# Five-layer gated graph network on layer-normalised node features with masked residual

A Trainium2 kernel in raw Bass, and a series of changes to it. Each change is traced through the code, then its result is given.

The kernel works on 16 pairs of graphs in groups of four; each group runs five layers, so 80 steps, and the middle of every group is a `Fori` loop. Each pair is first prepared in stages: moments on vector, reciprocal root and shift on pool, a relu on scalar, then a split of the state into fp16 high and low halves in `hN` and `hT`. In a step the tensor engine aggregates the next pair, if one follows, over its adjacency tile and forms the gate products in PSUM, scalar applies sigmoid and tanh, and vector and pool combine them into the new `h`. Each engine runs its own `step` function over `STRETCHES`, and counting semaphores order all traffic between engines, with counts that are constants in the setup and are otherwise computed from the step, pair or group. Finished pairs are transposed, masked, added to `xs` and stored from the two `y` buffers.

## The reference

~~~python
import numpy as np
import jax
import jax.numpy as jnp
def _softmax(x, axis=-1):
    return jax.nn.softmax(x, axis=axis)
def _gelu(x):
    return jax.nn.gelu(x, approximate=True)
def _silu(x):
    return jax.nn.silu(x)
def _sigmoid(x):
    return jax.nn.sigmoid(x)
def _layernorm(x, axis=-1, eps=1e-05):
    m = jnp.mean(x, axis=axis, keepdims=True)
    v = jnp.var(x, axis=axis, keepdims=True)
    return (x - m) / jnp.sqrt(v + eps)
def _scatter_add(tgt, idx, src, axis=0):
    return tgt.at[idx].add(src)
def _segment_sum(src, seg, n):
    return jax.ops.segment_sum(src, seg, n)
kernel_name = 'mk_adj_preln_d1_adj_r2_8ef8c2'
def setup_inputs(seed: int=0):
    np.random.seed(seed)
    _w = jnp.asarray
    def _rec_inputs():
        import jax
        import jax.numpy as jnp
        _gk = jax.random.key(seed)
        x = 7.22e-05 + 1 * jax.random.normal(jax.random.fold_in(_gk, 1), (32, 256, 128), jnp.float32)
        _a = jax.random.bernoulli(jax.random.fold_in(_gk, 2), 0.0078125, (32, 256, 256))
        _af = _a.astype(jnp.float32)
        adj = _af
        _nm = jnp.ones((32, 256), dtype=bool)
        nodemask = jnp.where(_nm, 1.0, 0.0).astype(jnp.float32)
        return (x, adj, nodemask)
    x, adj, nodemask = _rec_inputs()
    def _L0_gnn_setup():
        import jax, jax.numpy as jnp
        import numpy as np
        B, N, D, C, L = (64, 256, 128, 128, 5)
        EDGE_P = 0.02
        def _gru_cell(m, h, w_ih, w_hh, b_ih, b_hh):
            gi = m @ w_ih.T + b_ih
            gh = h @ w_hh.T + b_hh
            i_r, i_z, i_n = jnp.split(gi, 3, axis=-1)
            h_r, h_z, h_n = jnp.split(gh, 3, axis=-1)
            r = jax.nn.sigmoid(i_r + h_r)
            z = jax.nn.sigmoid(i_z + h_z)
            n = jnp.tanh(i_n + r * h_n)
            return (1.0 - z) * n + z * h
        key = jax.random.key(seed)
        ks = jax.random.split(key, 8)
        x = jax.random.normal(ks[0], (B, N, D), dtype=jnp.float32)
        adj = (jax.random.uniform(ks[1], (B, N, N)) < EDGE_P).astype(jnp.float32)
        mask = jnp.ones((B, N), dtype=jnp.float32)
        s = 1.0 / np.sqrt(C).astype(np.float32)
        weight = jax.random.uniform(ks[2], (L, C, C), minval=-s, maxval=s, dtype=jnp.float32)
        w_ih = jax.random.uniform(ks[3], (3 * C, C), minval=-s, maxval=s, dtype=jnp.float32)
        w_hh = jax.random.uniform(ks[4], (3 * C, C), minval=-s, maxval=s, dtype=jnp.float32)
        b_ih = jax.random.uniform(ks[5], (3 * C,), minval=-s, maxval=s, dtype=jnp.float32)
        b_hh = jax.random.uniform(ks[6], (3 * C,), minval=-s, maxval=s, dtype=jnp.float32)
        return dict(x=x, adj=adj, mask=mask, weight=weight, w_ih=w_ih, w_hh=w_hh, b_ih=b_ih, b_hh=b_hh)
    _L0_gnn_all = _L0_gnn_setup()
    _L0_gnn_in = {k: v for k, v in _L0_gnn_all.items() if k in ('weight', 'w_ih', 'w_hh', 'b_ih', 'b_hh')}
    del _L0_gnn_all
    return {'x': x, 'adj': adj, 'nodemask': nodemask, 'L0_gnn_weight': _L0_gnn_in['weight'], 'L0_gnn_w_ih': _L0_gnn_in['w_ih'], 'L0_gnn_w_hh': _L0_gnn_in['w_hh'], 'L0_gnn_b_ih': _L0_gnn_in['b_ih'], 'L0_gnn_b_hh': _L0_gnn_in['b_hh']}
def reference(x, adj, nodemask, L0_gnn_weight, L0_gnn_w_ih, L0_gnn_w_hh, L0_gnn_b_ih, L0_gnn_b_hh):
    import jax
    import jax.numpy as jnp
    def _L0_gnn_ref(x, adj, mask, weight, w_ih, w_hh, b_ih, b_hh):
        import jax, jax.numpy as jnp
        import numpy as np
        B, N, D, C, L = (64, 256, 128, 128, 5)
        EDGE_P = 0.02
        def _gru_cell(m, h, w_ih, w_hh, b_ih, b_hh):
            gi = m @ w_ih.T + b_ih
            gh = h @ w_hh.T + b_hh
            i_r, i_z, i_n = jnp.split(gi, 3, axis=-1)
            h_r, h_z, h_n = jnp.split(gh, 3, axis=-1)
            r = jax.nn.sigmoid(i_r + h_r)
            z = jax.nn.sigmoid(i_z + h_z)
            n = jnp.tanh(i_n + r * h_n)
            return (1.0 - z) * n + z * h
        A = (adj != 0).astype(x.dtype)
        h = x
        for l in range(weight.shape[0]):
            m = jnp.einsum('bnd,de->bne', h, weight[l])
            agg = jnp.einsum('bij,bid->bjd', A, m)
            h = _gru_cell(agg, h, w_ih, w_hh, b_ih, b_hh)
        return h * mask[..., None]
    h = jnp.maximum(_layernorm(x, axis=-1), 0.0)
    x = x + _L0_gnn_ref(h, adj, nodemask, L0_gnn_weight, L0_gnn_w_ih, L0_gnn_w_hh, L0_gnn_b_ih, L0_gnn_b_hh)
    return x
_drawn_inputs = setup_inputs
def setup_inputs(seed=0):
    import zlib
    import numpy as np
    out = dict(_drawn_inputs(seed))
    spreads = {}
    factors = {}
    for name, (base, spread) in spreads.items():
        noise = np.random.default_rng([zlib.crc32(name.encode()), seed]).standard_normal(out[name].shape)
        drawn = base * np.exp(spread * noise) if base else spread * noise
        out[name] = jnp.asarray(drawn.astype(out[name].dtype))
    for name, factor in factors.items():
        out[name] = (out[name] * factor).astype(out[name].dtype)
    return out
~~~

## The kernel

This version passes the check below.

~~~python
from contextlib import ExitStack
import concourse.bass as bass
from concourse import mybir
FP32 = mybir.dt.float32
FP16 = mybir.dt.float16
I32 = mybir.dt.int32
ALU = mybir.AluOpType
ACT = mybir.ActivationFunctionType
AX = mybir.AxisListType
B, N, D, L = 32, 256, 128, 5
G3 = 3 * D
PAIRS = B // 2
COLS = 2 * N
LOG_PAIRS = PAIRS.bit_length() - 1
CH = COLS // 128
STEPS = L * PAIRS
GP = 4
LOG_GP = GP.bit_length() - 1
GSTEPS = L * GP
GLAST = GSTEPS - GP
PREP = 4
STRETCHES = [(False, -PREP, 0)]
for _g in range(0, STEPS, GSTEPS):
    STRETCHES += [(False, _g, _g + GP), (True, _g + GP, _g + GLAST), (False, _g + GLAST, _g + GSTEPS)]
STRETCHES += [(False, STEPS, STEPS + 3)]
EPS = 1e-5
S_H = 256.0
S_A = 1.0 / 16.0
S_AGG = S_H * S_A
S_V = 2.0 ** 14
def gnn_program(nc, x, adj, nodemask, weight, w_ih, w_hh, b_ih, b_hh, out):
    x_v = x.rearrange("(t b) (k q) d -> t q (b k) d", b=2, q=128)
    adj_v = adj.rearrange("(t b) (k q) j -> t q (b k) j", b=2, q=128)
    out_v = out.rearrange("(t b) (k q) d -> t q (b k) d", b=2, q=128)
    mask_v = nodemask.rearrange("b (k q) -> (b k) q", q=128)
    ctx = ExitStack()
    with ctx:
        def sb(name, shape, dt):
            return ctx.enter_context(nc.sbuf_tensor(name, shape, dt))
        def pb(name, shape, dt=FP32):
            return ctx.enter_context(nc.psum_tensor(name, shape, dt))
        def sem(name):
            return ctx.enter_context(nc.semaphore(name))
        xs = sb("xs", [128, PAIRS, CH, D], FP32)
        h = sb("h", [128, PAIRS, COLS], FP32)
        hT = sb("hT", [128, PAIRS, 2, COLS], FP16)
        hN = sb("hN", [128, PAIRS, 2, CH, D], FP16)
        A = sb("A", [128, PAIRS, CH, N], FP16)
        VT = sb("VT", [128, L, 2, G3], FP16)
        WT = sb("WT", [128, 2, G3], FP16)
        ident = sb("ident", [128, 128], FP32)
        ones_row = sb("ones_row", [1, 128], FP32)
        minus_half = sb("minus_half", [128, CH], FP32)
        rows = sb("rows", [70, 128], FP32)
        mask_t = sb("mask_t", [128, 2 * B], FP32)
        bias = sb("bias", [128, 6], FP32)
        bias_r = sb("bias_r", [128, 1], FP32)
        bias_z = sb("bias_z", [128, 1], FP32)
        bias_hn = sb("bias_hn", [128, 1], FP32)
        w_max = sb("w_max", [128, 3], FP32)
        warm = sb("warm", [1, 1], FP32)
        top = sb("top", [1, 8], FP32)
        scales = sb("scales", [128, 3], FP32)
        adj_in = [sb(f"adj_in{i}", [128, CH, N], FP32) for i in range(2)]
        stats = [sb(f"stats{i}", [128, CH, 6], FP32) for i in range(2)]
        moments = [sb(f"moments{i}", [128, CH, 2], FP32) for i in range(2)]
        var_s = [sb(f"var_s{i}", [128, CH], FP32) for i in range(2)]
        minus_mean = [sb(f"minus_mean{i}", [128, CH], FP32) for i in range(2)]
        rstd = [sb(f"rstd{i}", [128, CH], FP32) for i in range(2)]
        shift = [sb(f"shift{i}", [128, CH], FP32) for i in range(2)]
        h0 = [sb(f"h0{i}", [128, CH, D], FP32) for i in range(2)]
        agg = [sb(f"agg{i}", [128, 2, COLS], FP16) for i in range(2)]
        ru = [sb(f"ru{i}", [128, COLS], FP32) for i in range(2)]
        z = [sb(f"z{i}", [128, COLS], FP32) for i in range(2)]
        n = [sb(f"n{i}", [128, COLS], FP32) for i in range(2)]
        zh = [sb(f"zh{i}", [128, COLS], FP32) for i in range(2)]
        raw = h[:, GP:PAIRS, :].rearrange("p a c -> p (a c)")
        w_raw = raw[:, 0:L * D].rearrange("p (l e) -> p l e", l=L)
        ih_raw = raw[:, 640:1024].rearrange("p (g e) -> p g e", g=3)
        hh_raw = raw[:, 1024:1408].rearrange("p (g e) -> p g e", g=3)
        ihT = raw[:, 1408:1792]
        wlT = raw[:, 1792:2432].rearrange("p (l d) -> p l d", l=L)
        y = [adj_in[1][:, 2 * i:2 * i + 2, :].rearrange("p a c -> p (a c)") for i in range(2)]
        p_r = pb("p_r", [128, COLS])
        p_z = pb("p_z", [128, COLS])
        p_in = pb("p_in", [128, COLS])
        p_hn = pb("p_hn", [128, COLS])
        p_agg = [pb(f"p_agg{i}", [128, COLS]) for i in range(2)]
        p_y = pb("p_y", [128, COLS])
        p_s = pb("p_s", [128, COLS])
        s_small_in = sem("small_in")
        s_w_in = [sem(f"w_in{i}") for i in range(3)]
        s_x_in = [sem(f"x_in{i}") for i in range(2)]
        s_adj_in = sem("adj_in_sem")
        s_out = [sem(f"out_sent{i}") for i in range(2)]
        s_pool_own = sem("pool_own")
        s_ident = sem("ident_ready")
        s_ones = sem("ones_ready")
        s_dve_own = sem("dve_own")
        s_pe_setup = sem("pe_setup")
        s_setup_used = sem("setup_used")
        s_whi = sem("weights_hi")
        s_weights = sem("weights_ready")
        s_scales = sem("scales_ready")
        s_bias = sem("bias_ready")
        s_stats_own = sem("stats_own")
        s_moments = sem("moments_ready")
        s_var = sem("var_ready")
        s_rstd = sem("rstd_ready")
        s_shift = sem("shift_ready")
        s_x0 = sem("h0_ready")
        s_h0hi = sem("h0_hi_ready")
        s_h0lo = sem("h0_lo_ready")
        s_ht0 = sem("hT0_ready")
        s_h0 = sem("h0_in_h")
        s_a = sem("a_ready")
        s_agg = sem("agg_done")
        s_agghi = sem("agg_hi_ready")
        s_agglo = sem("agg_lo_ready")
        s_pr = sem("p_r_done")
        s_pz = sem("p_z_done")
        s_pin = sem("p_in_done")
        s_r = sem("r_ready")
        s_z = sem("z_ready")
        s_t = sem("t_ready")
        s_u = sem("u_ready")
        s_n = sem("n_ready")
        s_v = sem("v_own")
        s_zh = sem("zh_ready")
        s_hnew = sem("h_new_ready")
        s_hi = sem("hi_ready")
        s_lo = sem("lo_ready")
        s_hn = [sem(f"hN_ready{i}") for i in range(2)]
        s_ty = sem("ty_done")
        s_ym = sem("y_masked")
        s_y = sem("y_ready")
        block = ctx.enter_context(nc.Block())
        OWN_MAX, OWN_TOP = 1, 8
        def wait(eng, s, count):
            if isinstance(count, int) and count <= 0:
                return
            eng.wait_ge(s, count)
        def group(k):
            return k // GSTEPS
        def slot(s, k):
            return (s & (GP - 1)) + GP * group(k)
        def half(s):
            return s >> 1
        def real(k):
            return 0 <= k < STEPS
        def inner(k):
            return real(k) and k % GSTEPS < GLAST
        def end(k):
            return real(k) and not inner(k)
        def inner_count(s, k):
            return s - GP * group(k)
        def end_count(s, k):
            return s - GLAST * (group(k) + 1)
        def first(k):
            return real(k) and k % GSTEPS < GP
        def prepared(s, k, stage):
            if -PREP + stage <= k < GP - PREP + stage:
                return s + PREP - stage, (k + PREP - stage) % 2
            start = GSTEPS * group(k) + GP
            if k >= 0 and start <= k < STEPS - GSTEPS and k % GP == stage:
                return ((s - start) >> LOG_GP) + GP * (group(k) + 1), 0
            return None
        def before(q):
            return q - 1 if isinstance(q, int) and q < GP else q
        def run(eng, step):
            for loop, a, b in STRETCHES:
                if loop:
                    with eng.Fori(a // GP, b // GP) as i:
                        for k in range(GP):
                            step(i * GP + k, a + k)
                else:
                    for s in range(a, b):
                        step(s, s)
        @block.sync
        def _(sp):
            def pair_of(q):
                return nc.s_assert_within(q, 0, PAIRS - 1, skip_runtime_bounds_check_because="the loops end there")
            def slot_of(s, k):
                if isinstance(s, int):
                    return slot(s, k)
                return pair_of(s - (s >> LOG_GP) * GP + GP * group(k))
            def to_nodes(pair):
                return sp.dma_start_transpose(hN[:, pair, :, :, :].rearrange("p t c d -> p (t c) d"),
                                              hT[:, pair, :, :].rearrange("p t c -> p (t c)"))
            def to_features(pair):
                return sp.dma_start_transpose(hT[:, pair, :, :].rearrange("p t (c q) -> p (t c) q", c=CH),
                                              hN[:, pair, :, :, :].rearrange("p t c d -> p (t c d)"))
            def load_adj(q, w):
                wait(sp, s_adj_in, 16 * q)
                wait(sp, s_a, before(q))
                sp.dma_start(adj_in[w][:, :, :], adj_v[pair_of(q)]).then_inc(s_adj_in, 16)
            def load_x(q):
                wait(sp, s_x_in[1], 16 * (q - 2))
                sp.dma_start(xs[:, pair_of(q), :, :], x_v[pair_of(q)]).then_inc(s_x_in[1], 16)
            def step(s, k):
                if k >= 0 and (p := prepared(s, k, 0)):
                    load_adj(*p)
                    if GP <= k < STEPS - GSTEPS - GP:
                        load_x(p[0] + 1)
                if p := prepared(s, k, 2):
                    q, _ = p
                    wait(sp, s_h0lo, q + 1)
                    wait(sp, s_ht0, 16 * q)
                    to_features(pair_of(q)).then_inc(s_ht0, 16)
                if inner(k - 1):
                    o, w = s - 1, (k - 1) % 2
                    wait(sp, s_lo, inner_count(o, k - 1) + 1)
                    wait(sp, s_hn[w], 16 * half(inner_count(o, k - 1)))
                    to_nodes(slot_of(o, k - 1)).then_inc(s_hn[w], 16)
                if -PREP + 1 < k < 0 and (p := prepared(s, k, 0)):
                    load_adj(*p)
                if k == 0:
                    load_x(GP)
                if end(k - 2):
                    o = s - 2
                    e = end_count(o, k - 2)
                    wait(sp, s_y, e + 1)
                    sp.dma_start(out_v[slot_of(o, k - 2)], y[k % 2].rearrange("p (c d) -> p c d", c=CH)
                                 ).then_inc(s_out[k % 2], 16)
            sp.dma_start(xs[:, 0, :, :], x_v[0]).then_inc(s_x_in[0], 16)
            sp.dma_start(w_raw, weight.rearrange("l d e -> d l e")).then_inc(s_w_in[2], 16)
            sp.dma_start(xs[:, 1, :, :], x_v[1]).then_inc(s_x_in[1], 16)
            load_adj(0, 0)
            sp.wait_ge(s_x_in[1], 16)
            sp.dma_start(xs[:, 2:GP, :, :].rearrange("q t c d -> q (t c) d"),
                         x_v[2:GP].rearrange("t q c d -> q (t c) d")).then_inc(s_x_in[1], 16)
            load_adj(1, 1)
            run(sp, step)
            for w in range(2):
                sp.wait_ge(s_out[w], 16 * (PAIRS // 2))
        @block.tensor
        def _(pe):
            def setup(k):
                if k == -PREP:
                    pe.wait_ge(s_ident, 1)
                    pe.wait_ge(s_w_in[0], 16)
                    for g in range(3):
                        t = nc.tensor.transpose(p_r[:, g * D:(g + 1) * D], ih_raw[:, g, :], ident[:, :])
                    t.then_inc(s_pe_setup, 1)
                    pe.wait_ge(s_w_in[2], 16)
                    for l in range(L):
                        bank = p_z if l < 4 else p_in
                        c = (l % 4) * D
                        t = nc.tensor.transpose(bank[:, c:c + D], w_raw[:, l, :], ident[:, :])
                    t.then_inc(s_pe_setup, 1)
                    pe.wait_ge(s_w_in[1], 16)
                    for g in range(3):
                        nc.tensor.transpose(p_hn[:, g * D:(g + 1) * D], hh_raw[:, g, :], ident[:, :])
                if k == -PREP + 1:
                    pe.wait_ge(s_dve_own, OWN_MAX)
                    for i in range(3):
                        t = nc.tensor.transpose(p_s[0:1, i * 128:(i + 1) * 128], w_max[:, i:i + 1], ident[:, :])
                    t.then_inc(s_pe_setup, 1)
                    pe.wait_ge(s_setup_used, 1)
                    for l, bank in ((0, p_agg[1]), (1, p_in)):
                        nc.tensor.matmul(bank[:, 0:G3], wlT[:, l, :], ihT[:, :], start=True, stop=True
                                         ).then_inc(s_pe_setup, 1)
                    pe.wait_ge(s_ones, 1)
                    pe.wait_ge(s_dve_own, OWN_TOP)
                    nc.tensor.matmul(p_s[:, 384:387], ones_row[0:1, :], top[0:1, 0:3], start=True, stop=True
                                     ).then_inc(s_pe_setup, 1)
                if k == -PREP + 2:
                    pe.wait_ge(s_small_in, 48)
                    pe.wait_ge(s_scales, 1)
                    nc.tensor.transpose(p_s[:, 0:70], rows[:, :], ident[0:70, 0:70]
                                        ).then_inc(s_pe_setup, 1)
                if 1 <= k < GP:
                    l = k + 1
                    wait(pe, s_weights, l)
                    wait(pe, s_bias, 1)
                    nc.tensor.matmul(p_s[:, 0:G3], wlT[:, l, :], ihT[:, :], start=True, stop=True
                                     ).then_inc(s_pe_setup, 1)
            def aggregate(s, k):
                if not real(k + 1):
                    return
                a, w = s + 1, (k + 1) % 2
                pair = slot(a, k + 1)
                if first(k + 1):
                    wait(pe, s_h0lo, pair + 1)
                    wait(pe, s_a, pair + 1)
                    if k + 1 == 1:
                        pe.wait_ge(s_weights, 1)
                else:
                    wait(pe, s_hn[w], 16 * (half(inner_count(a - GP, k + 1)) + 1))
                wait(pe, s_agglo, a - 1)
                for b in range(2):
                    for m in range(4):
                        hf, part = m // 2, m % 2
                        t = nc.tensor.matmul(p_agg[w][:, b * N:(b + 1) * N], hN[:, pair, part, 2 * b + hf, :],
                                             A[:, pair, 2 * b + hf, :], start=(m == 0), stop=(m == 3))
                t.then_inc(s_agg, 1)
            def step(s, k):
                if k < 0:
                    setup(k)
                if end(k - 2):
                    o = s - 2
                    e = end_count(o, k - 2)
                    wait(pe, s_hnew, o + 1)
                    wait(pe, s_ym, e)
                    for c in range(CH):
                        t = nc.tensor.transpose(p_y[:, c * 128:(c + 1) * 128],
                                                h[:, slot(o, k - 2), c * 128:(c + 1) * 128], ident[:, :])
                    t.then_inc(s_ty, 1)
                if k != 0:
                    aggregate(s, k)
                if real(k):
                    layer = (s - GSTEPS * group(k)) >> LOG_GP
                    pair = slot(s, k)
                    hi, lo = hT[:, pair, 0, :], hT[:, pair, 1, :]
                    ahi, alo = agg[k % 2][:, 0, :], agg[k % 2][:, 1, :]
                    def products(bank, gate, table, data, start, stop):
                        c = gate * D
                        nc.tensor.matmul(bank[:, :], table[:, 0, c:c + D], data[0], start=start, stop=False)
                        nc.tensor.matmul(bank[:, :], table[:, 0, c:c + D], data[1], start=False, stop=False)
                        return nc.tensor.matmul(bank[:, :], table[:, 1, c:c + D], data[0], start=False, stop=stop)
                    V = VT[:, layer, :, :]
                    if k == 0:
                        pe.wait_ge(s_weights, 1)
                    if k == GP:
                        pe.wait_ge(s_weights, L)
                    if first(k):
                        wait(pe, s_ht0, 16 * (pair + 1))
                    wait(pe, s_t, s)
                    products(p_hn, 2, WT, (hi, lo), True, True)
                    wait(pe, s_r, s)
                    products(p_r, 0, WT, (hi, lo), True, False)
                    wait(pe, s_agglo, s + 1)
                    products(p_r, 0, V, (ahi, alo), False, True).then_inc(s_pr, 1)
                    if k == 0:
                        aggregate(s, k)
                    wait(pe, s_z, s)
                    products(p_z, 1, WT, (hi, lo), True, False)
                    products(p_z, 1, V, (ahi, alo), False, True).then_inc(s_pz, 1)
                    setup(k)
                    if k == 0:
                        pe.wait_ge(s_weights, 2)
                    wait(pe, s_u, s)
                    products(p_in, 2, V, (ahi, alo), True, True).then_inc(s_pin, 1)
            run(pe, step)
        @block.scalar
        def _(act):
            def setup(k):
                if k == -PREP:
                    act.dma_start(ih_raw, w_ih.rearrange("(g f) e -> f g e", g=3)).then_inc(s_w_in[0], 16)
                    act.dma_start(hh_raw, w_hh.rearrange("(g f) e -> f g e", g=3)).then_inc(s_w_in[1], 16)
                    act.wait_ge(s_ones, 1)
                    nc.scalar.activation(warm[:, :], ones_row[0:1, 0:1], ACT.Sigmoid)
                    act.dma_start(rows[0:64, :], mask_v).then_inc(s_small_in, 16)
                    act.dma_start(rows[64:67, :], b_ih.rearrange("(g f) -> g f", g=3)).then_inc(s_small_in, 16)
                    act.dma_start(rows[67:70, :], b_hh.rearrange("(g f) -> g f", g=3)).then_inc(s_small_in, 16)
                    act.wait_ge(s_pe_setup, 1)
                    nc.scalar.activation(ihT[:, :], p_r[:, 0:G3], ACT.Copy)
                    act.wait_ge(s_pe_setup, 2)
                    nc.scalar.activation(wlT[:, 0:4, :].rearrange("p l d -> p (l d)"), p_z[:, :], ACT.Copy)
                    nc.scalar.activation(wlT[:, 4, :], p_in[:, 0:D], ACT.Copy).then_inc(s_setup_used, 1)
                if k == -PREP + 3:
                    act.wait_ge(s_scales, 1)
                    nc.scalar.activation(WT[:, 0, :], p_hn[:, 0:G3], ACT.Copy, scale=scales[:, 1:2])
                    act.wait_ge(s_pe_setup, 4)
                    nc.scalar.activation(VT[:, 0, 0, :], p_agg[1][:, 0:G3], ACT.Copy, scale=scales[:, 0:1]
                                         ).then_inc(s_whi, 1)
                if 1 <= k < GP:
                    l = k + 1
                    act.wait_ge(s_pe_setup, 6 + l)
                    nc.scalar.activation(VT[:, l, 0, :], p_s[:, 0:G3], ACT.Copy, scale=scales[:, 0:1]
                                         ).then_inc(s_whi, 1)
            def first_state(s, k, part):
                if p := prepared(s, k, 1):
                    q, w = p
                    if part == 0:
                        wait(act, s_shift, q + 1)
                        wait(act, s_h0lo, before(q))
                    for c in range(2 * part, 2 * part + 2):
                        t = nc.scalar.activation(h0[w][:, c, :], xs[:, q, c, :], ACT.Relu,
                                                 bias=shift[w][:, c:c + 1], scale=rstd[w][:, c:c + 1])
                    if part == 1:
                        t.then_inc(s_x0, 1)
            def step(s, k):
                if k < 0:
                    setup(k)
                if real(k - 1):
                    o = s - 1
                    wait(act, s_u, o + 1)
                    nc.scalar.activation(n[(k - 1) % 2][:, :], ru[(k - 1) % 2][:, :], ACT.Tanh,
                                         bias=bias[:, 2:3], scale=scales[:, 2:3]).then_inc(s_n, 1)
                if real(k + 1):
                    a, w = s + 1, (k + 1) % 2
                    wait(act, s_agg, a + 1)
                    wait(act, s_pin, a - 1)
                    nc.scalar.activation(agg[w][:, 0, :], p_agg[w][:, :], ACT.Copy).then_inc(s_agghi, 1)
                if p := prepared(s, k, 2):
                    q, w = p
                    wait(act, s_x0, q + 1)
                    nc.scalar.activation(hN[:, q, 0, :, :], h0[w][:, :, :], ACT.Copy).then_inc(s_h0hi, 1)
                first_state(s, k, 0)
                if k == -PREP + 3:
                    act.wait_ge(s_pe_setup, 5)
                    nc.scalar.activation(VT[:, 1, 0, :], p_in[:, 0:G3], ACT.Copy, scale=scales[:, 0:1]
                                         ).then_inc(s_whi, 1)
                if real(k):
                    if k == 0:
                        act.wait_ge(s_bias, 1)
                    wait(act, s_pr, s + 1)
                    wait(act, s_n, s - 1)
                    nc.scalar.activation(ru[k % 2][:, :], p_r[:, :], ACT.Sigmoid, bias=bias_r[:, :],
                                         scale=scales[:, 2:3]).then_inc(s_r, 1)
                if inner(k - 1):
                    o = s - 1
                    pair = slot(o, k - 1)
                    wait(act, s_hnew, o + 1)
                    nc.scalar.activation(hT[:, pair, 0, :], h[:, pair, :], ACT.Copy).then_inc(s_hi, 1)
                if real(k):
                    wait(act, s_pz, s + 1)
                    wait(act, s_hnew, s - 1)
                    nc.scalar.activation(z[k % 2][:, :], p_z[:, :], ACT.Sigmoid, bias=bias_z[:, :],
                                         scale=scales[:, 2:3]).then_inc(s_z, 1)
                if k >= 0:
                    setup(k)
                first_state(s, k, 1)
            run(act, step)
        @block.vector
        def _(dve):
            own = [0]
            def chained(ins):
                own[0] += 1
                ins.then_inc(s_dve_own, 1)
                dve.wait_ge(s_dve_own, own[0])
            def setup(k):
                if k == -PREP:
                    dve.wait_ge(s_w_in[0], 16)
                    nc.vector.tensor_reduce(w_max[:, 0:1], ih_raw, AX.XY, ALU.max, apply_absolute_value=True)
                    dve.wait_ge(s_w_in[2], 16)
                    nc.vector.tensor_reduce(w_max[:, 1:2], w_raw, AX.XY, ALU.max, apply_absolute_value=True)
                    dve.wait_ge(s_w_in[1], 16)
                    chained(nc.vector.tensor_reduce(w_max[:, 2:3], hh_raw, AX.XY, ALU.max, apply_absolute_value=True))
                    assert own[0] == OWN_MAX
                if k == -PREP + 1:
                    dve.wait_ge(s_pe_setup, 3)
                    chained(nc.vector.tensor_reduce(top[:, 4:7], p_s[0:1, 0:384].rearrange("p (i c) -> p i c", i=3),
                                                    AX.X, ALU.max))
                    chained(nc.vector.tensor_scalar(top[:, 4:5], top[:, 4:5], float(D), top[:, 5:6],
                                                    ALU.mult, ALU.mult))
                    chained(nc.vector.tensor_tensor(top[:, 3:4], top[:, 4:5], top[:, 6:7], ALU.max))
                    chained(nc.vector.tensor_scalar(top[:, 3:4].bitcast(I32), top[:, 3:4].bitcast(I32), 0x7F800000,
                                                    None, ALU.bitwise_and))
                    chained(nc.vector.tensor_scalar(top[:, 3:4], top[:, 3:4], 2.0 ** -60, 2.0 ** 100,
                                                    ALU.max, ALU.min))
                    chained(nc.vector.reciprocal(top[:, 7:8], top[:, 3:4]))
                    nc.vector.tensor_scalar(top[:, 2:3], top[:, 3:4], 1.0 / (S_V * S_AGG), None, ALU.mult)
                    nc.vector.tensor_scalar(top[:, 1:2], top[:, 7:8], S_V * S_AGG / S_H, None, ALU.mult)
                    chained(nc.vector.tensor_scalar(top[:, 0:1], top[:, 7:8], S_V, None, ALU.mult))
                    assert own[0] == OWN_TOP
                if k == 0:
                    dve.wait_ge(s_whi, 2)
                    nc.vector.scalar_tensor_tensor(VT[:, 1, 1, :], p_in[:, 0:G3], scales[:, 0:1], VT[:, 1, 0, :],
                                                   ALU.mult, ALU.subtract).then_inc(s_weights, 1)
                    dve.wait_ge(s_pe_setup, 7)
                    nc.vector.tensor_scalar(mask_t[:, :], p_s[:, 0:64], 1.0 / S_H, None, ALU.mult)
                    chained(nc.vector.tensor_copy(bias[:, :], p_s[:, 64:70]))
                    nc.vector.tensor_tensor(bias_r[:, :], bias[:, 0:1], bias[:, 3:4], ALU.add)
                    nc.vector.tensor_tensor(bias_z[:, :], bias[:, 1:2], bias[:, 4:5], ALU.add)
                    nc.vector.tensor_scalar(bias_hn[:, :], bias[:, 5:6], scales[:, 0:1], S_AGG, ALU.mult, ALU.mult
                                            ).then_inc(s_bias, 1)
                if 1 <= k < GP:
                    l = k + 1
                    dve.wait_ge(s_whi, 1 + l)
                    nc.vector.scalar_tensor_tensor(VT[:, l, 1, :], p_s[:, 0:G3], scales[:, 0:1], VT[:, l, 0, :],
                                                   ALU.mult, ALU.subtract).then_inc(s_weights, 1)
            def moments_of(s, k):
                if p := prepared(s, k, 0):
                    q, w = p
                    for c in range(CH):
                        t = nc.vector.bn_aggr(moments[w][:, c, :], stats[w][:, c, :])
                    t.then_inc(s_moments, 1)
                    wait(dve, s_moments, q + 1)
                    wait(dve, s_shift, before(q))
                    nc.vector.tensor_scalar(var_s[w][:, :], moments[w][:, :, 1], EPS, 1.0 / S_H ** 2,
                                            ALU.add, ALU.mult)
                    nc.vector.tensor_scalar(minus_mean[w][:, :], moments[w][:, :, 0], -1.0, None, ALU.mult
                                            ).then_inc(s_var, 1)
            def adjacency_tile(s, k):
                if p := prepared(s, k, 1 if k < GP else 2):
                    q, w = p
                    wait(dve, s_adj_in, 16 * (q + 1))
                    nc.vector.tensor_scalar(A[:, q, :, :], adj_in[w][:, :, :], 0.0, S_A,
                                            ALU.not_equal, ALU.mult).then_inc(s_a, 1)
            def step(s, k):
                if real(k - 1):
                    o, w = s - 1, (k - 1) % 2
                    wait(dve, s_pin, o + 1)
                    wait(dve, s_t, o + 1)
                    nc.vector.tensor_tensor(ru[w][:, :], ru[w][:, :], p_in[:, :], ALU.add).then_inc(s_u, 1)
                if k == -PREP + 3:
                    dve.wait_ge(s_whi, 1)
                    nc.vector.scalar_tensor_tensor(WT[:, 1, :], p_hn[:, 0:G3], scales[:, 1:2], WT[:, 0, :],
                                                   ALU.mult, ALU.subtract)
                    nc.vector.scalar_tensor_tensor(VT[:, 0, 1, :], p_agg[1][:, 0:G3], scales[:, 0:1], VT[:, 0, 0, :],
                                                   ALU.mult, ALU.subtract).then_inc(s_weights, 1)
                if p := prepared(s, k, 0):
                    q, w = p
                    if k == -PREP:
                        dve.wait_ge(s_x_in[0], 16)
                    else:
                        wait(dve, s_x_in[1], 16 * min(q, 2) if k <= 0 else 16 * (q - 1))
                    for c in range(CH):
                        t = nc.vector.bn_stats(stats[w][:, c, :], xs[:, q, c, :])
                    t.then_inc(s_stats_own, 1)
                    wait(dve, s_stats_own, q + 1)
                if k < 0:
                    moments_of(s, k)
                if end(k - 2):
                    o, w = s - 2, k % 2
                    e = end_count(o, k - 2)
                    wait(dve, s_ty, e + 1)
                    wait(dve, s_out[w], 16 * half(e))
                    nc.vector.tensor_tensor(y[w].rearrange("p (c d) -> p c d", c=CH),
                                            p_y[:, :].rearrange("p (c d) -> p c d", c=CH),
                                            mask_t[:, bass.ds(slot(o, k - 2) * CH, CH)].unsqueeze(2)
                                            .to_broadcast([128, CH, D]), ALU.mult).then_inc(s_ym, 1)
                if real(k - 1):
                    o, w = s - 1, (k - 1) % 2
                    wait(dve, s_n, o + 1)
                    nc.vector.scalar_tensor_tensor(n[w][:, :], z[w][:, :], 1.0, n[w][:, :],
                                                   ALU.subtract, ALU.mult).then_inc(s_v, 1)
                if k >= 0:
                    moments_of(s, k)
                if k <= 0:
                    setup(k)
                if k < 0:
                    adjacency_tile(s, k)
                if k == -PREP + 1:
                    dve.wait_ge(s_pe_setup, 6)
                    nc.vector.tensor_copy(scales[:, :], p_s[:, 384:387]).then_inc(s_scales, 1)
                if real(k + 1):
                    a, w = s + 1, (k + 1) % 2
                    wait(dve, s_agghi, a + 1)
                    nc.vector.tensor_tensor(agg[w][:, 1, :], p_agg[w][:, :], agg[w][:, 0, :], ALU.subtract
                                            ).then_inc(s_agglo, 1)
                if real(k - 1):
                    o, w = s - 1, (k - 1) % 2
                    wait(dve, s_v, o + 1)
                    wait(dve, s_zh, o + 1)
                    nc.vector.scalar_tensor_tensor(h[:, slot(o, k - 1), :], n[w][:, :], -S_H, zh[w][:, :],
                                                   ALU.mult, ALU.add).then_inc(s_hnew, 1)
                if real(k):
                    wait(dve, s_r, s + 1)
                    nc.vector.scalar_tensor_tensor(ru[k % 2][:, :], p_hn[:, :], bias_hn[:, :], ru[k % 2][:, :],
                                                   ALU.add, ALU.mult).then_inc(s_t, 1)
                if k > 0:
                    setup(k)
                if k >= 0:
                    adjacency_tile(s, k)
                if p := prepared(s, k, 3):
                    q, _ = p
                    wait(dve, s_ht0, 16 * (q + 1))
                    nc.vector.tensor_tensor(h[:, q, :], hT[:, q, 0, :], hT[:, q, 1, :], ALU.add).then_inc(s_h0, 1)
            nc.vector.memset(ones_row[:, :], 1.0).then_inc(s_ones, 1)
            run(dve, step)
        @block.gpsimd
        def _(pool):
            nc.gpsimd.memset(minus_half[:, :], -0.5)
            nc.gpsimd.memset(ident[:, :], 0.0).then_inc(s_pool_own, 1)
            pool.wait_ge(s_pool_own, 1)
            nc.gpsimd.affine_select(out=ident[:, :], in_=ident[:, :], compare_op=ALU.not_equal, fill=1.0, base=0,
                                    pattern=[[-1, 128]], channel_multiplier=1).then_inc(s_ident, 1)
            def step(s, k):
                if p := prepared(s, k, 2):
                    q, w = p
                    wait(pool, s_h0hi, q + 1)
                    nc.gpsimd.tensor_tensor(hN[:, q, 1, :, :], h0[w][:, :, :], hN[:, q, 0, :, :], ALU.subtract
                                            ).then_inc(s_h0lo, 1)
                if p := prepared(s, k, 0):
                    q, w = p
                    wait(pool, s_var, q + 1)
                    wait(pool, s_x0, before(q))
                    nc.gpsimd.tensor_tensor(rstd[w][:, :], var_s[w][:, :], minus_half[:, :], ALU.pow
                                            ).then_inc(s_rstd, 1)
                    wait(pool, s_rstd, q + 1)
                    nc.gpsimd.tensor_tensor(shift[w][:, :], minus_mean[w][:, :], rstd[w][:, :], ALU.mult
                                            ).then_inc(s_shift, 1)
                if end(k - 2):
                    o, w = s - 2, k % 2
                    wait(pool, s_ym, end_count(o, k - 2) + 1)
                    nc.gpsimd.tensor_tensor(y[w], y[w], xs[:, slot(o, k - 2), :, :].rearrange("p c d -> p (c d)"),
                                            ALU.add).then_inc(s_y, 1)
                if inner(k - 1):
                    o = s - 1
                    pair = slot(o, k - 1)
                    wait(pool, s_hi, inner_count(o, k - 1) + 1)
                    nc.gpsimd.tensor_tensor(hT[:, pair, 1, :], h[:, pair, :], hT[:, pair, 0, :], ALU.subtract
                                            ).then_inc(s_lo, 1)
                if real(k):
                    if first(k):
                        wait(pool, s_h0, slot(s, k) + 1)
                    wait(pool, s_z, s + 1)
                    wait(pool, s_hnew, s - 1)
                    nc.gpsimd.tensor_tensor(zh[k % 2][:, :], z[k % 2][:, :], h[:, slot(s, k), :], ALU.mult
                                            ).then_inc(s_zh, 1)
            run(pool, step)
_INS = ["x", "adj", "nodemask", "L0_gnn_weight", "L0_gnn_w_ih", "L0_gnn_w_hh", "L0_gnn_b_ih", "L0_gnn_b_hh"]
def kernel(**inputs):
    import numpy as _np
    import concourse.bacc as _bacc
    from concourse import mybir as _mybir
    from concourse.bass_utils import run_bass_kernel_spmd as _run
    nc = _bacc.Bacc("TRN2", target_bir_lowering=False, num_devices=1)
    arrays, args = {}, []
    for name in _INS:
        a = _np.ascontiguousarray(inputs[name])
        arrays[f"in_{name}"] = a
        args.append(nc.dram_tensor(f"in_{name}", a.shape, _mybir.dt.from_np(a.dtype), kind="ExternalInput").ap())
    args.append(nc.dram_tensor("out_0", (B, N, D), FP32, kind="ExternalOutput").ap())
    gnn_program(nc, *args)
    return _run(nc, [arrays], core_ids=[0]).results[0]["out_0"]
~~~

## The check

Each version is built for the chip and then run in the instruction-level simulator with its race detector on. The run must end, and the outputs must be finite and agree with the reference within bounds. A version can fail by a data race (a PSUM bank conflict among them), a semaphore race, a deadlock, NaN or inf, wrong values, a read of memory that it has not written, or a refusal by the build. The simulator fills memory that was never written with NaN and refuses most reads of bytes that still belong to an earlier tile.

## Change 1, to the kernel above

This one passes the check and is taken as given; some later changes start from it.

~~~diff
--- before.py
+++ after.py
@@ -569,11 +569,6 @@
             nc.gpsimd.affine_select(out=ident[:, :], in_=ident[:, :], compare_op=ALU.not_equal, fill=1.0, base=0,
                                     pattern=[[-1, 128]], channel_multiplier=1).then_inc(s_ident, 1)
             def step(s, k):
-                if p := prepared(s, k, 2):
-                    q, w = p
-                    wait(pool, s_h0hi, q + 1)
-                    nc.gpsimd.tensor_tensor(hN[:, q, 1, :, :], h0[w][:, :, :], hN[:, q, 0, :, :], ALU.subtract
-                                            ).then_inc(s_h0lo, 1)
                 if p := prepared(s, k, 0):
                     q, w = p
                     wait(pool, s_var, q + 1)
@@ -601,6 +596,11 @@
                     wait(pool, s_hnew, s - 1)
                     nc.gpsimd.tensor_tensor(zh[k % 2][:, :], z[k % 2][:, :], h[:, slot(s, k), :], ALU.mult
                                             ).then_inc(s_zh, 1)
+                if p := prepared(s, k, 1):
+                    q, w = p
+                    wait(pool, s_h0hi, q + 1)
+                    nc.gpsimd.tensor_tensor(hN[:, q, 1, :, :], h0[w][:, :, :], hN[:, q, 0, :, :], ALU.subtract
+                                            ).then_inc(s_h0lo, 1)
             run(pool, step)
 _INS = ["x", "adj", "nodemask", "L0_gnn_weight", "L0_gnn_w_ih", "L0_gnn_w_hh", "L0_gnn_b_ih", "L0_gnn_b_hh"]
 def kernel(**inputs):
~~~

## Change 2, on top of change 1

~~~diff
--- before.py
+++ after.py
@@ -18,7 +18,7 @@
 LOG_GP = GP.bit_length() - 1
 GSTEPS = L * GP
 GLAST = GSTEPS - GP
-PREP = 4
+PREP = 3
 STRETCHES = [(False, -PREP, 0)]
 for _g in range(0, STEPS, GSTEPS):
     STRETCHES += [(False, _g, _g + GP), (True, _g + GP, _g + GLAST), (False, _g + GLAST, _g + GSTEPS)]
@@ -198,10 +198,6 @@
                 wait(sp, s_x_in[1], 16 * (q - 2))
                 sp.dma_start(xs[:, pair_of(q), :, :], x_v[pair_of(q)]).then_inc(s_x_in[1], 16)
             def step(s, k):
-                if k >= 0 and (p := prepared(s, k, 0)):
-                    load_adj(*p)
-                    if GP <= k < STEPS - GSTEPS - GP:
-                        load_x(p[0] + 1)
                 if p := prepared(s, k, 2):
                     q, _ = p
                     wait(sp, s_h0lo, q + 1)
@@ -393,12 +389,7 @@
                     wait(act, s_agg, a + 1)
                     wait(act, s_pin, a - 1)
                     nc.scalar.activation(agg[w][:, 0, :], p_agg[w][:, :], ACT.Copy).then_inc(s_agghi, 1)
-                if p := prepared(s, k, 2):
-                    q, w = p
-                    wait(act, s_x0, q + 1)
-                    nc.scalar.activation(hN[:, q, 0, :, :], h0[w][:, :, :], ACT.Copy).then_inc(s_h0hi, 1)
-                first_state(s, k, 0)
-                if k == -PREP + 3:
+                if k == -PREP + 2:
                     act.wait_ge(s_pe_setup, 5)
                     nc.scalar.activation(VT[:, 1, 0, :], p_in[:, 0:G3], ACT.Copy, scale=scales[:, 0:1]
                                          ).then_inc(s_whi, 1)
@@ -414,6 +405,10 @@
                     pair = slot(o, k - 1)
                     wait(act, s_hnew, o + 1)
                     nc.scalar.activation(hT[:, pair, 0, :], h[:, pair, :], ACT.Copy).then_inc(s_hi, 1)
+                if p := prepared(s, k, 1):
+                    q, w = p
+                    wait(act, s_x0, q + 1)
+                    nc.scalar.activation(hN[:, q, 0, :, :], h0[w][:, :, :], ACT.Copy).then_inc(s_h0hi, 1)
                 if real(k):
                     wait(act, s_pz, s + 1)
                     wait(act, s_hnew, s - 1)
@@ -421,7 +416,14 @@
                                          scale=scales[:, 2:3]).then_inc(s_z, 1)
                 if k >= 0:
                     setup(k)
-                first_state(s, k, 1)
+                if p := prepared(s, k, 0):
+                    q, w = p
+                    wait(act, s_shift, q + 1)
+                    wait(act, s_h0lo, before(q))
+                    for c in range(CH):
+                        t = nc.scalar.activation(h0[w][:, c, :], xs[:, q, c, :], ACT.Relu,
+                                                 bias=shift[w][:, c:c + 1], scale=rstd[w][:, c:c + 1])
+                    t.then_inc(s_x0, 1)
             run(act, step)
         @block.vector
         def _(dve):
@@ -455,6 +457,12 @@
                     nc.vector.tensor_scalar(top[:, 1:2], top[:, 7:8], S_V * S_AGG / S_H, None, ALU.mult)
                     chained(nc.vector.tensor_scalar(top[:, 0:1], top[:, 7:8], S_V, None, ALU.mult))
                     assert own[0] == OWN_TOP
+                if k == -PREP + 2:
+                    dve.wait_ge(s_whi, 1)
+                    nc.vector.scalar_tensor_tensor(WT[:, 1, :], p_hn[:, 0:G3], scales[:, 1:2], WT[:, 0, :],
+                                                   ALU.mult, ALU.subtract)
+                    nc.vector.scalar_tensor_tensor(VT[:, 0, 1, :], p_agg[1][:, 0:G3], scales[:, 0:1], VT[:, 0, 0, :],
+                                                   ALU.mult, ALU.subtract).then_inc(s_weights, 1)
                 if k == 0:
                     dve.wait_ge(s_whi, 2)
                     nc.vector.scalar_tensor_tensor(VT[:, 1, 1, :], p_in[:, 0:G3], scales[:, 0:1], VT[:, 1, 0, :],
@@ -484,7 +492,7 @@
                     nc.vector.tensor_scalar(minus_mean[w][:, :], moments[w][:, :, 0], -1.0, None, ALU.mult
                                             ).then_inc(s_var, 1)
             def adjacency_tile(s, k):
-                if p := prepared(s, k, 1 if k < GP else 2):
+                if p := prepared(s, k, 1):
                     q, w = p
                     wait(dve, s_adj_in, 16 * (q + 1))
                     nc.vector.tensor_scalar(A[:, q, :, :], adj_in[w][:, :, :], 0.0, S_A,
@@ -495,12 +503,6 @@
                     wait(dve, s_pin, o + 1)
                     wait(dve, s_t, o + 1)
                     nc.vector.tensor_tensor(ru[w][:, :], ru[w][:, :], p_in[:, :], ALU.add).then_inc(s_u, 1)
-                if k == -PREP + 3:
-                    dve.wait_ge(s_whi, 1)
-                    nc.vector.scalar_tensor_tensor(WT[:, 1, :], p_hn[:, 0:G3], scales[:, 1:2], WT[:, 0, :],
-                                                   ALU.mult, ALU.subtract)
-                    nc.vector.scalar_tensor_tensor(VT[:, 0, 1, :], p_agg[1][:, 0:G3], scales[:, 0:1], VT[:, 0, 0, :],
-                                                   ALU.mult, ALU.subtract).then_inc(s_weights, 1)
                 if p := prepared(s, k, 0):
                     q, w = p
                     if k == -PREP:
@@ -569,6 +571,11 @@
             nc.gpsimd.affine_select(out=ident[:, :], in_=ident[:, :], compare_op=ALU.not_equal, fill=1.0, base=0,
                                     pattern=[[-1, 128]], channel_multiplier=1).then_inc(s_ident, 1)
             def step(s, k):
+                if p := prepared(s, k, 2):
+                    q, w = p
+                    wait(pool, s_h0hi, q + 1)
+                    nc.gpsimd.tensor_tensor(hN[:, q, 1, :, :], h0[w][:, :, :], hN[:, q, 0, :, :], ALU.subtract
+                                            ).then_inc(s_h0lo, 1)
                 if p := prepared(s, k, 0):
                     q, w = p
                     wait(pool, s_var, q + 1)
@@ -596,11 +603,6 @@
                     wait(pool, s_hnew, s - 1)
                     nc.gpsimd.tensor_tensor(zh[k % 2][:, :], z[k % 2][:, :], h[:, slot(s, k), :], ALU.mult
                                             ).then_inc(s_zh, 1)
-                if p := prepared(s, k, 1):
-                    q, w = p
-                    wait(pool, s_h0hi, q + 1)
-                    nc.gpsimd.tensor_tensor(hN[:, q, 1, :, :], h0[w][:, :, :], hN[:, q, 0, :, :], ALU.subtract
-                                            ).then_inc(s_h0lo, 1)
             run(pool, step)
 _INS = ["x", "adj", "nodemask", "L0_gnn_weight", "L0_gnn_w_ih", "L0_gnn_w_hh", "L0_gnn_b_ih", "L0_gnn_b_hh"]
 def kernel(**inputs):
~~~

This change sets `PREP` to 3, shifts the first-state work on scalar and pool, moves some weight setup, and removes one of the sync engine's load blocks. Two things are to be checked: whether `load_adj` and `load_x` are issued for every pair whose data vector awaits, and whether `WT[:, 0, :]` and `VT[:, 0, 0, :]` are written before vector's `s_whi` wait lets it read them.

The preamble issues `load_adj(0, 0)` and `load_adj(1, 1)`. With `PREP = 3`, the range `-PREP + 1 < k < 0` leaves k = -1, which loads pair 2. Stage 0 of pair 3 falls at k = 0, outside the range, so `s_adj_in` stops at 48 while vector asks for 64 in step 1. That is a fault, but it lies in step 1 of vector's queue.

Scalar writes `WT[:, 0, :]` and `VT[:, 0, 0, :]` under `if k == -PREP + 3`, now k = 0, where `setup` runs after both sigmoids. Its copy into `VT[:, 1, 0, :]` sits under `if k == -PREP + 2`, k = -1, and makes the first increment of `s_whi`. Vector's setup at k = -1 passes `dve.wait_ge(s_whi, 1)` on that increment and reads `WT[:, 0, :]` to form `WT[:, 1, :]`.

The write cannot come sooner. Before that write scalar's step 0 waits for `s_pr`, the tensor engine's step 0 waits for `s_weights` at 1, and vector raises that after this read. Vector therefore reads `WT` unwritten, two steps before the missing load matters.

Verdict: it reads memory that it has not written, or goes out of bounds.

Result: the version read memory that it had not written, or went out of bounds.

~~~text
RuntimeError: Attempt to read data for sbuf tensor WT (id: 12) accessed memory that's uninitialized
~~~

## Change 3, on top of change 1

~~~diff
--- before.py
+++ after.py
@@ -18,7 +18,7 @@
 LOG_GP = GP.bit_length() - 1
 GSTEPS = L * GP
 GLAST = GSTEPS - GP
-PREP = 4
+PREP = 3
 STRETCHES = [(False, -PREP, 0)]
 for _g in range(0, STEPS, GSTEPS):
     STRETCHES += [(False, _g, _g + GP), (True, _g + GP, _g + GLAST), (False, _g + GLAST, _g + GSTEPS)]
@@ -198,10 +198,6 @@
                 wait(sp, s_x_in[1], 16 * (q - 2))
                 sp.dma_start(xs[:, pair_of(q), :, :], x_v[pair_of(q)]).then_inc(s_x_in[1], 16)
             def step(s, k):
-                if k >= 0 and (p := prepared(s, k, 0)):
-                    load_adj(*p)
-                    if GP <= k < STEPS - GSTEPS - GP:
-                        load_x(p[0] + 1)
                 if p := prepared(s, k, 2):
                     q, _ = p
                     wait(sp, s_h0lo, q + 1)
@@ -212,10 +208,12 @@
                     wait(sp, s_lo, inner_count(o, k - 1) + 1)
                     wait(sp, s_hn[w], 16 * half(inner_count(o, k - 1)))
                     to_nodes(slot_of(o, k - 1)).then_inc(s_hn[w], 16)
-                if -PREP + 1 < k < 0 and (p := prepared(s, k, 0)):
-                    load_adj(*p)
                 if k == 0:
                     load_x(GP)
+                if k > -PREP + 1 and (p := prepared(s, k, 0)):
+                    load_adj(*p)
+                    if GP <= k < STEPS - GSTEPS - GP:
+                        load_x(p[0] + 1)
                 if end(k - 2):
                     o = s - 2
                     e = end_count(o, k - 2)
@@ -358,7 +356,7 @@
                     act.wait_ge(s_pe_setup, 2)
                     nc.scalar.activation(wlT[:, 0:4, :].rearrange("p l d -> p (l d)"), p_z[:, :], ACT.Copy)
                     nc.scalar.activation(wlT[:, 4, :], p_in[:, 0:D], ACT.Copy).then_inc(s_setup_used, 1)
-                if k == -PREP + 3:
+                if k == -PREP + 2:
                     act.wait_ge(s_scales, 1)
                     nc.scalar.activation(WT[:, 0, :], p_hn[:, 0:G3], ACT.Copy, scale=scales[:, 1:2])
                     act.wait_ge(s_pe_setup, 4)
@@ -393,12 +391,7 @@
                     wait(act, s_agg, a + 1)
                     wait(act, s_pin, a - 1)
                     nc.scalar.activation(agg[w][:, 0, :], p_agg[w][:, :], ACT.Copy).then_inc(s_agghi, 1)
-                if p := prepared(s, k, 2):
-                    q, w = p
-                    wait(act, s_x0, q + 1)
-                    nc.scalar.activation(hN[:, q, 0, :, :], h0[w][:, :, :], ACT.Copy).then_inc(s_h0hi, 1)
-                first_state(s, k, 0)
-                if k == -PREP + 3:
+                if k == -PREP + 2:
                     act.wait_ge(s_pe_setup, 5)
                     nc.scalar.activation(VT[:, 1, 0, :], p_in[:, 0:G3], ACT.Copy, scale=scales[:, 0:1]
                                          ).then_inc(s_whi, 1)
@@ -414,6 +407,10 @@
                     pair = slot(o, k - 1)
                     wait(act, s_hnew, o + 1)
                     nc.scalar.activation(hT[:, pair, 0, :], h[:, pair, :], ACT.Copy).then_inc(s_hi, 1)
+                if p := prepared(s, k, 1):
+                    q, w = p
+                    wait(act, s_x0, q + 1)
+                    nc.scalar.activation(hN[:, q, 0, :, :], h0[w][:, :, :], ACT.Copy).then_inc(s_h0hi, 1)
                 if real(k):
                     wait(act, s_pz, s + 1)
                     wait(act, s_hnew, s - 1)
@@ -421,7 +418,14 @@
                                          scale=scales[:, 2:3]).then_inc(s_z, 1)
                 if k >= 0:
                     setup(k)
-                first_state(s, k, 1)
+                if p := prepared(s, k, 0):
+                    q, w = p
+                    wait(act, s_shift, q + 1)
+                    wait(act, s_h0lo, before(q))
+                    for c in range(CH):
+                        t = nc.scalar.activation(h0[w][:, c, :], xs[:, q, c, :], ACT.Relu,
+                                                 bias=shift[w][:, c:c + 1], scale=rstd[w][:, c:c + 1])
+                    t.then_inc(s_x0, 1)
             run(act, step)
         @block.vector
         def _(dve):
@@ -455,6 +459,12 @@
                     nc.vector.tensor_scalar(top[:, 1:2], top[:, 7:8], S_V * S_AGG / S_H, None, ALU.mult)
                     chained(nc.vector.tensor_scalar(top[:, 0:1], top[:, 7:8], S_V, None, ALU.mult))
                     assert own[0] == OWN_TOP
+                if k == -PREP + 2:
+                    dve.wait_ge(s_whi, 1)
+                    nc.vector.scalar_tensor_tensor(WT[:, 1, :], p_hn[:, 0:G3], scales[:, 1:2], WT[:, 0, :],
+                                                   ALU.mult, ALU.subtract)
+                    nc.vector.scalar_tensor_tensor(VT[:, 0, 1, :], p_agg[1][:, 0:G3], scales[:, 0:1], VT[:, 0, 0, :],
+                                                   ALU.mult, ALU.subtract).then_inc(s_weights, 1)
                 if k == 0:
                     dve.wait_ge(s_whi, 2)
                     nc.vector.scalar_tensor_tensor(VT[:, 1, 1, :], p_in[:, 0:G3], scales[:, 0:1], VT[:, 1, 0, :],
@@ -484,7 +494,7 @@
                     nc.vector.tensor_scalar(minus_mean[w][:, :], moments[w][:, :, 0], -1.0, None, ALU.mult
                                             ).then_inc(s_var, 1)
             def adjacency_tile(s, k):
-                if p := prepared(s, k, 1 if k < GP else 2):
+                if p := prepared(s, k, 1):
                     q, w = p
                     wait(dve, s_adj_in, 16 * (q + 1))
                     nc.vector.tensor_scalar(A[:, q, :, :], adj_in[w][:, :, :], 0.0, S_A,
@@ -495,12 +505,6 @@
                     wait(dve, s_pin, o + 1)
                     wait(dve, s_t, o + 1)
                     nc.vector.tensor_tensor(ru[w][:, :], ru[w][:, :], p_in[:, :], ALU.add).then_inc(s_u, 1)
-                if k == -PREP + 3:
-                    dve.wait_ge(s_whi, 1)
-                    nc.vector.scalar_tensor_tensor(WT[:, 1, :], p_hn[:, 0:G3], scales[:, 1:2], WT[:, 0, :],
-                                                   ALU.mult, ALU.subtract)
-                    nc.vector.scalar_tensor_tensor(VT[:, 0, 1, :], p_agg[1][:, 0:G3], scales[:, 0:1], VT[:, 0, 0, :],
-                                                   ALU.mult, ALU.subtract).then_inc(s_weights, 1)
                 if p := prepared(s, k, 0):
                     q, w = p
                     if k == -PREP:
~~~

This change sets `PREP` to 3, moves scalar's first-state work and the weight setup a stage earlier, and merges the sync engine's in-step adjacency loads into one later block. Two things are to be checked: whether `load_adj` and `load_x` serve every pair before vector needs it, and whether the waits on `s_x0`, `s_h0hi`, `s_h0lo` and `s_h0` form no cycle across the engines.

The preamble loads adjacency pairs 0 and 1, and `k > -PREP + 1` admits k = -1 and 0 for pairs 2 and 3. Their `s_a` waits, 1 and 2, are met by vector's steps -2 and -1; vector takes pair 3 in step 1. From s = 4 on, stage 0 loads pairs 4 to 15, ending at s = 56, and vector's tile follows one step later. `load_x(GP)` at k = 0 and `load_x(p[0] + 1)` bring pairs 4 to 15, each at least four steps before its `bn_stats`. Every pair is served.

For a pair q below 4, pool's shift and then scalar's relus with `s_x0` come in step q - 3. The copy raising `s_h0hi` and pool's closing `s_h0lo` come in step q - 2, sync's transpose in step q - 1, and vector's `s_h0` in step q, where pool's `zh` awaits it. The relus' wait for `s_h0lo` at q - 1 concerns pair q - 2, finished in step q - 4. Vector's step q needs `s_zh` from pool's step q - 1. Pairs from 4 on pass the same stages in four successive steps, one pair at a time. No edge leads forward. Scalar also writes `WT[:, 0, :]` in step -1 before its first `s_whi`.

Verdict: it passes the check.

Result: the version passed the check.

## Change 4, on top of change 3

~~~diff
--- before.py
+++ after.py
@@ -162,7 +162,7 @@
             if -PREP + stage <= k < GP - PREP + stage:
                 return s + PREP - stage, (k + PREP - stage) % 2
             start = GSTEPS * group(k) + GP
-            if k >= 0 and start <= k < STEPS - GSTEPS and k % GP == stage:
+            if start <= k < STEPS - GSTEPS and k % GP == stage:
                 return ((s - start) >> LOG_GP) + GP * (group(k) + 1), 0
             return None
         def before(q):
@@ -367,17 +367,6 @@
                     act.wait_ge(s_pe_setup, 6 + l)
                     nc.scalar.activation(VT[:, l, 0, :], p_s[:, 0:G3], ACT.Copy, scale=scales[:, 0:1]
                                          ).then_inc(s_whi, 1)
-            def first_state(s, k, part):
-                if p := prepared(s, k, 1):
-                    q, w = p
-                    if part == 0:
-                        wait(act, s_shift, q + 1)
-                        wait(act, s_h0lo, before(q))
-                    for c in range(2 * part, 2 * part + 2):
-                        t = nc.scalar.activation(h0[w][:, c, :], xs[:, q, c, :], ACT.Relu,
-                                                 bias=shift[w][:, c:c + 1], scale=rstd[w][:, c:c + 1])
-                    if part == 1:
-                        t.then_inc(s_x0, 1)
             def step(s, k):
                 if k < 0:
                     setup(k)
~~~

This change drops the `k >= 0` test from the second condition of `prepared` and deletes the scalar function `first_state`. Two things are to be checked: whether `prepared` returns, for every stage and every negative `k`, only the pairs due at that step, and whether no remaining code on the scalar engine calls `first_state` or relies on its increment of `s_x0`.

For k = -3, -2 and -1, `group(k)` is -1 and `start` is -16. Without the sign test the second condition holds wherever `k % GP == stage`: stage 1 at -3, stage 2 at -2, stage 3 at -1. Each time (s + 16) >> 2 is 3 and `GP * (group(k) + 1)` is 0, so `prepared` returns (3, 0), a pair due at k = 1, 2 and 3.

The scalar step already holds the relus inline under `prepared(s, k, 0)`, with `t.then_inc(s_x0, 1)` after them, so deleting `first_state` takes no increment away. That inline block stands below the stage-1 copy.

In step -3 scalar enters the stage-1 block with q = 3 and waits for `s_x0` at 4. The count is 0, and the first increment lies behind this wait in scalar's own queue. Pool ends step -3 waiting for `s_h0hi` at 4 from scalar. Sync in step -2 waits for `s_h0lo` at 4 from pool. Vector's step -3 tile waits for `s_adj_in` at 64; the preamble gives 32, and the next load is behind sync's wait. Scalar's wait on its own later increment cannot open.

Verdict: it deadlocks.

Result: the version deadlocked.

~~~text
DeadlockException: Deadlock detected!
simulate(): machine quiescent with 37 timeline(s) still parked — deadlock:
  core 0 I-3385: parked on SemWait { wait: SyncWait { sync_type: semaphore, id: 124, ant_name: Some("h0_ready"), wait_mode: sem_ge_imm, wait_value: Some(4), wait_reg: None }, receive_overhead_ns: 8 }
  core 0 I-3387: parked on DeviceAcquire { device: Engine { engine: Activation, component: WAIT_STAGE }, role: OTHER, parts: DeviceParts { mask: 65535, mode: 0 } }
  core 0 I-3388: parked on DeviceAcquire { device: Engine { engine: Activation, component: WAIT_STAGE }, role: OTHER, parts: DeviceParts { mask: 65535, mode: 0 } }
  core 0 I-3389: parked on DeviceAcquire { device: Engine { engine: Activation, component: WAIT_STAGE }, role: OTHER, parts: DeviceParts { mask: 65535, mode: 0 } }
[cut]
~~~
